# Splitting the FFN weight loads of the last attention turn into smaller transfers and moving the down-weight conversion later

A Trainium2 kernel in raw Bass, reviewed for correctness before it was run.

## The reference

~~~python
import numpy as np
import jax
import jax.numpy as jnp
def _softmax(x, axis=-1):
    return jax.nn.softmax(x, axis=axis)
def _gelu(x):
    return jax.nn.gelu(x, approximate=True)
def _silu(x):
    return jax.nn.silu(x)
def _sigmoid(x):
    return jax.nn.sigmoid(x)
def _layernorm(x, axis=-1, eps=1e-05):
    m = jnp.mean(x, axis=axis, keepdims=True)
    v = jnp.var(x, axis=axis, keepdims=True)
    return (x - m) / jnp.sqrt(v + eps)
def _scatter_add(tgt, idx, src, axis=0):
    return tgt.at[idx].add(src)
def _segment_sum(src, seg, n):
    return jax.ops.segment_sum(src, seg, n)
kernel_name = 'mk_sandwich_d1_jaxref_r4_e963f2'
def setup_inputs(seed: int=0):
    np.random.seed(seed)
    _w = jnp.asarray
    def _L0_attn_setup():
        import jax, jax.numpy as jnp
        import numpy as np
        NUM_HEADS = 32
        HIDDEN = 512
        HEAD_DIM = HIDDEN // NUM_HEADS
        BATCH = 2
        SEQ = 512
        STD = 0.02
        def _split_heads(x):
            b, s, _ = x.shape
            return x.reshape(b, s, NUM_HEADS, HEAD_DIM).transpose(0, 2, 1, 3)
        key = jax.random.key(seed)
        ks = jax.random.split(key, 9)
        def w(k):
            return jax.random.normal(k, (HIDDEN, HIDDEN), dtype=jnp.float32) * STD
        return {'hidden_states': jax.random.normal(ks[0], (BATCH, SEQ, HIDDEN), dtype=jnp.float32), 'Wq': w(ks[1]), 'bq': jnp.zeros((HIDDEN,), jnp.float32), 'Wk': w(ks[2]), 'bk': jnp.zeros((HIDDEN,), jnp.float32), 'Wv': w(ks[3]), 'bv': jnp.zeros((HIDDEN,), jnp.float32), 'Wo': w(ks[4]), 'bo': jnp.zeros((HIDDEN,), jnp.float32)}
    _L0_attn_in = _L0_attn_setup()
    def _L0_ffn_setup():
        import jax, jax.numpy as jnp
        import numpy as np
        B, S, H, I = (1, 64, 512, 1536)
        def _quantized_matmul(x, w, scale):
            wq = w.astype(jnp.float8_e4m3fn).astype(x.dtype)
            y = jnp.einsum('bsi,io->bso', x, wq)
            return y * scale
        key = jax.random.key(seed)
        ks = jax.random.split(key, 7)
        return {'x': jax.random.normal(ks[0], (B, S, H), dtype=jnp.float32), 'gate_w': jax.random.normal(ks[1], (H, I), dtype=jnp.float32) * 0.02, 'up_w': jax.random.normal(ks[2], (H, I), dtype=jnp.float32) * 0.02, 'down_w': jax.random.normal(ks[3], (I, H), dtype=jnp.float32) * 0.02, 'gate_scale': jax.random.uniform(ks[4], (I,), dtype=jnp.float32, minval=0.5, maxval=1.5), 'up_scale': jax.random.uniform(ks[5], (I,), dtype=jnp.float32, minval=0.5, maxval=1.5), 'down_scale': jax.random.uniform(ks[6], (H,), dtype=jnp.float32, minval=0.5, maxval=1.5)}
    _L0_ffn_in = _L0_ffn_setup()
    _d = {'L0_attn_hidden_states': _L0_attn_in['hidden_states'], 'L0_attn_Wq': _L0_attn_in['Wq'], 'L0_attn_bq': _L0_attn_in['bq'], 'L0_attn_Wk': _L0_attn_in['Wk'], 'L0_attn_bk': _L0_attn_in['bk'], 'L0_attn_Wv': _L0_attn_in['Wv'], 'L0_attn_bv': _L0_attn_in['bv'], 'L0_attn_Wo': _L0_attn_in['Wo'], 'L0_attn_bo': _L0_attn_in['bo'], 'L0_ffn_gate_w': _L0_ffn_in['gate_w'], 'L0_ffn_up_w': _L0_ffn_in['up_w'], 'L0_ffn_down_w': _L0_ffn_in['down_w'], 'L0_ffn_gate_scale': _L0_ffn_in['gate_scale'], 'L0_ffn_up_scale': _L0_ffn_in['up_scale'], 'L0_ffn_down_scale': _L0_ffn_in['down_scale']}
    _x0 = _d['L0_attn_hidden_states']
    _d['L0_attn_hidden_states'] = jax.random.normal(jax.random.fold_in(jax.random.key(seed), 1), (8, 512, 512), dtype=_x0.dtype)
    del _x0
    return _d
def reference(L0_attn_hidden_states, L0_attn_Wq, L0_attn_bq, L0_attn_Wk, L0_attn_bk, L0_attn_Wv, L0_attn_bv, L0_attn_Wo, L0_attn_bo, L0_ffn_gate_w, L0_ffn_up_w, L0_ffn_down_w, L0_ffn_gate_scale, L0_ffn_up_scale, L0_ffn_down_scale):
    def _L0_attn_ref(hidden_states, Wq, bq, Wk, bk, Wv, bv, Wo, bo):
        import jax, jax.numpy as jnp
        import numpy as np
        NUM_HEADS = 32
        HIDDEN = 512
        HEAD_DIM = HIDDEN // NUM_HEADS
        BATCH = 2
        SEQ = 512
        STD = 0.02
        def _split_heads(x):
            b, s, _ = x.shape
            return x.reshape(b, s, NUM_HEADS, HEAD_DIM).transpose(0, 2, 1, 3)
        scale = 1.0 / jnp.sqrt(jnp.float32(HEAD_DIM))
        q = _split_heads(hidden_states @ Wq + bq)
        k = _split_heads(hidden_states @ Wk + bk)
        v = _split_heads(hidden_states @ Wv + bv)
        scores = jnp.einsum('bhqd,bhkd->bhqk', q, k) * scale
        probs = jax.nn.softmax(scores, axis=-1)
        ctx = jnp.einsum('bhqk,bhkd->bhqd', probs, v)
        b, h, s, d = ctx.shape
        ctx = ctx.transpose(0, 2, 1, 3).reshape(b, s, h * d)
        return ctx @ Wo + bo
    def _L0_ffn_ref(x, gate_w, up_w, down_w, gate_scale, up_scale, down_scale):
        import jax, jax.numpy as jnp
        import numpy as np
        B, S, H, I = (1, 64, 512, 1536)
        def _quantized_matmul(x, w, scale):
            wq = w.astype(jnp.float8_e4m3fn).astype(x.dtype)
            y = jnp.einsum('bsi,io->bso', x, wq)
            return y * scale
        gate = jax.nn.silu(_quantized_matmul(x, gate_w, gate_scale))
        up = _quantized_matmul(x, up_w, up_scale)
        fuse = gate * up
        return _quantized_matmul(fuse, down_w, down_scale)
    x = L0_attn_hidden_states
    x = x + _layernorm(_L0_attn_ref(_layernorm(x, axis=-1), L0_attn_Wq, L0_attn_bq, L0_attn_Wk, L0_attn_bk, L0_attn_Wv, L0_attn_bv, L0_attn_Wo, L0_attn_bo), axis=-1)
    x = x + _layernorm(_L0_ffn_ref(_layernorm(x, axis=-1), L0_ffn_gate_w, L0_ffn_up_w, L0_ffn_down_w, L0_ffn_gate_scale, L0_ffn_up_scale, L0_ffn_down_scale), axis=-1)
    return x
_drawn_inputs = setup_inputs
def setup_inputs(seed=0):
    import zlib
    import numpy as np
    out = dict(_drawn_inputs(seed))
    spreads = {'L0_attn_bq': (0.0, 0.8),
     'L0_attn_bk': (0.0, 0.8),
     'L0_attn_bv': (0.0, 0.1),
     'L0_attn_bo': (0.0, 0.1)}
    factors = {'L0_attn_Wq': 2.875, 'L0_attn_Wk': 2.825}
    for name, (base, spread) in spreads.items():
        noise = np.random.default_rng([zlib.crc32(name.encode()), seed]).standard_normal(out[name].shape)
        drawn = base * np.exp(spread * noise) if base else spread * noise
        out[name] = jnp.asarray(drawn.astype(out[name].dtype))
    for name, factor in factors.items():
        out[name] = (out[name] * factor).astype(out[name].dtype)
    return out
~~~

## The kernel before

This version passed the check below.

Parts that the change does not touch are left out, as marked.

~~~python
from contextlib import ExitStack
import concourse.bass as bass
from concourse import mybir
F32 = mybir.dt.float32
F32R = mybir.dt.float32r
F16 = mybir.dt.float16
BF16 = mybir.dt.bfloat16
I32 = mybir.dt.int32
ALU = mybir.AluOpType
ACT = mybir.ActivationFunctionType
AX = mybir.AxisListType
P = 128
NH = 32
D = 16
GH = 4
EPS = 1e-5
SETS = 4
LEAD = 28
RING = 3
UNIT = 4096.0
IDENT, SUMS, STACKS_CLEAR, ONES, CONSTS = 2, 5, 7, 8, 8
PRODUCTS = ((0, 0), (0, 1), (1, 0))
FILL = (1 + 2 * len(PRODUCTS)) * 16
PARTS = 2
MAXROWS = PARTS * 16
AGGR = 7
# ... lines 27 to 38 left out
def layer(nc, x, Wq, bq, Wk, bk, Wv, bv, Wo, bo, gate_w, up_w, down_w, gate_s, up_s, down_s, out):
    with ExitStack() as ctx:
        B, S, H = x.shape
        middle = nc.dram_tensor("middle_rows", [B + 1, S, H], F32, kind="Internal").ap()
        ident = ctx.enter_context(nc.sbuf_tensor("ident", [P, P], F32))
# ... lines 44 to 49 left out
def ffn_tiles(nc, ctx, B, S, H, I):
    T = S // P
    KC = H // P
    F = I // P
    sb = lambda name, shape, dt=F32: ctx.enter_context(nc.sbuf_tensor(name, shape, dt))
    ps = lambda name, shape: ctx.enter_context(nc.psum_tensor(name, shape, F32))
    sem = lambda name: ctx.enter_context(nc.semaphore(name))
# ... lines 57 to 91 left out
def attention_pass(nc, ctx, block, ident, x, Wq, bq, Wk, bk, Wv, bv, Wo, bo, ffn_weights, ffn_scales, middle):
    B, S, H = x.shape
    T = S // P
    KC = H // P
    G = NH // GH
    O = G // 2
    STEPS = G * T
    turns = ExitStack()
    sb = lambda name, shape, dt=F32: turns.enter_context(nc.sbuf_tensor(name, shape, dt))
    keep = lambda name, shape, dt=F32: ctx.enter_context(nc.sbuf_tensor(name, shape, dt, side="right"))
    ps = lambda name, shape: turns.enter_context(nc.psum_tensor(name, shape, F32))
    sem = lambda name: ctx.enter_context(nc.semaphore(name))
# ... lines 104 to 140 left out
    side = ps("side", [P, S])
    w_in = {n: sem(f"w{n}_in") for n in "qkvo"}
    b_in = sem("biases_in")
    w_split = sem("w_split")
# ... lines 145 to 194 left out
    MAXIMA = NH * T
# ... lines 196 to 204 left out
    def rot_step(b, n):
# ... lines 206 to 211 left out
        if XT0 <= n < XT0 + T and b < B - 1:
            out.append((("x", n - XT0), b + 1))
        if n >= STEPS - T and b == B - 1:
            out.append((("f", n - STEPS + T), b))
        return out
    rot_order = [(("x", t), 0) for t in range(T)] + list(rot_start(0, LEAD)) + [e for b in range(B) for n in range(STEPS) for e in rot_step(b, n)]
    rot_at = {e: p for p, e in enumerate(rot_order)}
    def probs_free(s):
# ... lines 220 to 228 left out
    NEXT = 17
    side_ends = {n: (what, i) for n, (what, i, _, last) in side_steps.items() if last == KC}
    side_items = ahead + [i for n, i in sorted(side_ends.items()) if i not in ahead]
    side_order = [(i, n) for n in range(B) for i in side_items if n > 0 or i[0] != "o"]
    side_at = {e: p for p, e in enumerate(side_order)}
    SIDES = len(side_order)
    START_BANKS = (side, cps, work[2])
# ... lines 236 to 248 left out
    def slots(g):
        s = g % SETS
        return slice(s * 2, s * 2 + 2)
    RAW_AT, MAGIC_AT, SUM_AT, BIG_AT, ROUND_AT, STORE_AT = (
        (1, 6, 11, 20, 26), (2, 7, 12, 22, 27), (3, 8, 13, 23, 28), (4, 9, 14, 24, 29), (5, 11, 15, 25, 30), (6, 12, 16, 26, 31))
    gate_w, up_w, down_w = ffn_weights
    I = gate_w.shape[1]
    gate_d = nc.dram_tensor("gate_rounded", [H, I], F16, kind="Internal").ap()
    up_d = nc.dram_tensor("up_rounded", [H, I], F16, kind="Internal").ap()
    down_d = nc.dram_tensor("down_rounded", [I, H], F16, kind="Internal").ap()
    w_raw, w_magic = shift[:], shift_bits[:].bitcast(F32)
    w_out = factor[:, 0, 0:H // 2].bitcast(F16)
    jobs = [(w[c * P:c * P + P, q * H:q * H + H], d[c * P:c * P + P, q * H:q * H + H])
            for q in range(I // H) for c in range(KC) for w, d in ((gate_w, gate_d), (up_w, up_d))]
    jobs += [(down_w[f * P:f * P + P, :], down_d[f * P:f * P + P, :]) for f in range(I // P)]
    raw_in = sem("w_raw_in")
    power = sem("w_power_ready")
    magic = sem("w_magic_ready")
    summed = sem("w_summed")
    rounded = sem("w_rounded_ready")
    big = sem("w_overflow_ready")
    not_number = sem("w_not_number_ready")
    quant = sem("w_quantised")
    quant_out = sem("w_quantised_out")
    def job_at(steps, b, n):
        j = b * len(steps) + steps.index(n) if n in steps else len(jobs)
        return j if j < len(jobs) else None
    turns.close()
    ffn = ffn_tiles(nc, ctx, B, S, H, I)
    XS = 1024.0
    shared = Shared()
    shared.ffn, shared.minus_half, shared.XS = ffn, minus_half, XS
    shared.side_free, shared.side_items = side_free, SIDES + T
    shared.rot_free, shared.rot_full, shared.rot_items = rot_free, rot_full, len(rot_order)
    shared.rows_out = rows_out
    @block.sync
    def _(sp):
        def load_weight(n, W, slot):
            dst = probs[:, slot]
            if n == "o":
                v = W.rearrange("(o e j d) n -> j e d o n", o=O, e=2, j=GH)
                for j in range(GH):
                    for e in range(2):
                        lo = 32 * j + D * e
                        sp.dma_start(dst[lo:lo + D, :, :], v[j, e]).then_inc(w_in[n], 16)
            else:
                sp.dma_start(dst, W.rearrange("(c p) n -> p c n", p=P)).then_inc(w_in[n], 16)
        def load_x(n):
            sp.dma_start(x_rows[:], x[n % B].rearrange("(t p) h -> p t h", p=P)).then_inc(x_in, 16)
        load_x(0)
        for i, bias in enumerate((bq, bk)):
            sp.dma_start(b_row[:, i, :], bias.rearrange("(a n) -> a n", a=1)).then_inc(b_rows_in, 16)
        load_weight("q", Wq, 0)
        load_weight("k", Wk, 1)
        sp.dma_start(bv_rows[:], bv.partition_broadcast(P)).then_inc(b_in, 16)
        sp.dma_start(bo_rows[:], bo.partition_broadcast(P)).then_inc(b_in, 16)
        sp.wait_ge(const_a, STACKS_CLEAR)
        sp.wait_ge(k_clear, 1)
        for r in range(PARTS):
            sp.dma_start(k_st[3 + 4 * r:P:64, :, :], q_st[2 * r:2 * r + 2, :, :]).then_inc(units_in, 16)
        sp.wait_ge(b_scaled, 2 * O)
# ... lines 310 to 314 left out
        def fill(n, g):
            half = slice(64 * (g % 2), 64 * (g % 2) + 64)
            sp.dma_start(q_st[3:P:4, slots(g), :], zeros[:]).then_inc(stack_in[g % SETS], 16)
            sp.wait_ge(side_free, side_at[("q", g // 2), n] + 1)
            for r, (part, _) in enumerate(PRODUCTS):
                sp.dma_start(q_st[r:P:4, slots(g), :], qkT[half, part, :]).then_inc(stack_in[g % SETS], 16)
            sp.wait_ge(side_free, side_at[("k", g // 2), n] + 1)
            for r, (_, part) in enumerate(PRODUCTS):
                sp.dma_start(k_st[r:P:4, slots(g), :], qkT[half, 2 + part, :]).then_inc(stack_in[g % SETS], 16)
        def max_rows(n, g):
            sp.wait_ge(rot_free, rot_at[("t", g), n] + 1)
# ... lines 326 to 342 left out
        def turn(b, last):
            for n in range(STEPS):
                if n % T == 0:
                    later, g = divmod(n // T + SETS - 1, G)
                    if b + later < B:
                        if b * STEPS + n:
                            sp.wait_ge(st_full, GH * (b * STEPS + n))
                        fill(b + later, g)
                if n % T == 1:
                    later, g = divmod(n // T + 1, G)
                    if b + later < B:
                        max_rows(b + later, g)
                if n == 6 and b:
                    load_residual(b, 0)
                    load_residual(b, 1)
                if n == 23 and b:
                    load_residual(b, 2)
                    load_residual(b, 3)
                    send_rows(b, 0)
                    send_rows(b, 1)
                if n == 27 and b:
                    send_rows(b, 2)
                    send_rows(b, 3)
                j = job_at(RAW_AT, b, n)
                if j is not None:
                    if j:
                        sp.wait_ge(quant, j)
                    sp.dma_start(w_raw, jobs[j][0]).then_inc(raw_in, 16)
                j = job_at(STORE_AT, b, n)
                if j is not None:
                    sp.wait_ge(quant, j + 1)
                    sp.dma_start(jobs[j][1], w_out).then_inc(quant_out, 16)
                if n == 14 and last:
                    sp.wait_ge(side_free, side_at[("k", KC - 1), b] + 1)
                    sp.wait_ge(rot_free, rot_at[("x", T - 1), b] + 1)
                    sp.wait_ge(rows_out, T * 16)
                    sp.dma_start(ffn.x_rows[:], middle[1].rearrange("(t p) h -> p t h", p=P)).then_inc(ffn.x_in, 16)
                    sp.wait_ge(quant_out, len(jobs) * 16)
                    sp.dma_start(ffn.gate_q[:], gate_d.rearrange("(c p) i -> p c i", p=P)).then_inc(ffn.w_in["gate"], 16)
                    sp.dma_start(ffn.up_q[:], up_d.rearrange("(c p) i -> p c i", p=P)).then_inc(ffn.w_in["up"], 16)
                    gate_s, up_s, down_s = ffn_scales
                    sp.dma_start(ffn.gs_in[:], gate_s.rearrange("(f p) -> p f", p=P), allow_slow_non_contiguous=True).then_inc(ffn.s_in, 16)
                    sp.dma_start(ffn.us_in[:], up_s.rearrange("(f p) -> p f", p=P), allow_slow_non_contiguous=True).then_inc(ffn.s_in, 16)
                    sp.dma_start(ffn.ds_rows[:], down_s.partition_broadcast(P)).then_inc(ffn.s_in, 16)
                    sp.dma_start(ffn.down_in[:], down_d.rearrange("(f p) h -> p f h", p=P)).then_inc(ffn.w_in["down"], 16)
                if n == 18 and b + 2 < B:
                    sp.wait_ge(rot_full, rot_at[("x", T - 1), b + 1] + 1)
                    load_x(b + 2)
        for b in range(0, B - 1):
            turn(b, False)
        turn(B - 1, True)
        load_residual(B, 0)
        load_residual(B, 1)
        def last_rows():
            for t in range(T):
                if t < T - 2:
                    load_residual(B, t + 2)
                send_rows(B, t)
            sp.wait_ge(rows_out, B * T * 16)
        shared.last_rows = last_rows
    @block.gpsimd
    def _(pool):
        def inverse_std(name, n):
            a = norms[name]
            pool.wait_ge(ln_step[name], (n + 1) * AGGR)
            pool.tensor_tensor(a["rstd"][:], a["varpe"][:], minus_half[:], ALU.pow).then_inc(ln_rstd[name], 1)
            pool.wait_ge(ln_rstd[name], n + 1)
            pool.tensor_tensor(a["offset"][:], a["mean"][:], a["rstd"][:], ALU.mult).then_inc(ln_offset[name], 1)
        pool.memset(ident[:], 0.0).then_inc(const_a, 1)
        pool.wait_ge(const_a, 1)
        pool.affine_select(out=ident[:], in_=ident[:], compare_op=ALU.not_equal, fill=1.0, base=0,
                           pattern=[[-1, P]], channel_multiplier=1).then_inc(const_a, 1)
        pool.memset(minus_half[:], -0.5).then_inc(const_a, 1)
        pool.memset(two[:], 2.0).then_inc(const_a, 1)
        pool.memset(ones[:].bitcast(F32), 1.0).then_inc(const_a, 1)
# ... lines 418 to 454 left out
        for i in range(2):
            for o in range(O):
                row, by = (a.rearrange("p (g u e d) -> p g e d u", g=2, u=2, e=2)
                           for a in (b_row[0:1, i, o * P:o * P + P], factor[0:1, i, o * P:o * P + P].bitcast(F32)))
                dst = b_turned[:, i, :].rearrange("p (g e d u o) -> p o g e d u", g=2, e=2, u=2, o=O)[:, o]
                pool.tensor_tensor(dst, row, by, ALU.mult).then_inc(b_scaled, 1)
        for c in range(KC):
            pool.wait_ge(w_high, 3 * KC + c + 1)
            pool.tensor_tensor(w_l["o"][:, c, :], probs[:, 1, c, :], w_h["o"][:, c, :].bitcast(F32), ALU.subtract).then_inc(o_low, 1)
        pool.wait_ge(const_a, CONSTS)
        def turn(b, last):
            for n in range(STEPS):
                if n == 1 and b:
                    times_reciprocal(b * O - 1, O - 1)
                if n == 2 and b:
                    normalise(b * O - 1, O - 1, None)
                if n == 5 and not last:
                    inverse_std("in", b + 1)
                if n == 10:
# ... lines 474 to 488 left out
                if n == 26:
                    times_reciprocal(b * O + 2, 2)
                if n == (28 if last else 27):
                    normalise(b * O + 2, 2, None)
                j = job_at(SUM_AT, b, n)
# ... lines 494 to 496 left out
                if j is not None:
                    weight_round(j)
                if last and n == 27:
                    pool.wait_ge(ffn.ln_step["in"], AGGR)
                    pool.tensor_tensor(ffn.norms["in"]["rstd"][:], ffn.norms["in"]["varpe"][:], minus_half[:], ALU.pow).then_inc(ffn.ln_rstd["in"], 1)
# ... lines 502 to 509 left out
    def _(act):
        act.sem_inc(p_full, PROBS0)
        act.preload_act_table_set("natural_log_exp_and_others")
        def squares(n):
            i = "qk".index(n)
            act.wait_ge(w_in[n], 16)
            for c in range(KC):
                act.activation((cT_h, cT_l)[i][:, c, :], probs[:, i, c, :], ACT.Square).then_inc(squared, 1)
        def weight_high(n):
            i = "qkvo".index(n)
            if n in "vo":
                act.wait_ge(w_in[n], 128 if n == "o" else 16)
            for c in range(KC):
                src, dst = probs[:, i % 2, c, :], w_h[n][:, c, :]
                if n in "qk":
                    act.wait_ge((q_scaled, k_scaled)[i], c + 1)
                    src = src.rearrange("p (a u e d) -> p a e d u", u=2, e=2, d=D)
                    dst = dst.rearrange("p (a e d u) -> p a e d u", u=2, e=2, d=D)
                act.copy(dst, src).then_inc(w_high, 1)
        def side_high(n, item, at):
            what, i = item
# ... lines 531 to 539 left out
            part = 2 * "qk".index(what)
            act.activation(qkT[:, part, :], bank[:], ACT.Identity, bias=b_qk[:, part // 2, i:i + 1]).then_inc(qk_h, 1)
        def turned_high(n, t):
            p = rot_at[("x", t), n]
            act.wait_ge(rot_full, p + 1)
            act.copy(xT_h[:, :, t * P:t * P + P], rot[p % RING][:].rearrange("p (c t) -> p c t", c=KC)).then_inc(xTh, 1)
        def normalise(name, rows, done, n, t):
            act.wait_ge(ln_offset[name], n + 1)
            act.activation(rows[:, t, :], rows[:, t, :], ACT.Identity, bias=norms[name]["offset"][:, t:t + 1],
                           scale=norms[name]["rstd"][:, t:t + 1]).then_inc(done, 1)
        def contexts_even(b, o):
            act.wait_ge(pv_done, PV0 + b * STEPS + (2 * o + 1) * T)
            if b * O + o > 1:
                act.wait_ge(c_l, b * O + o - 1)
# ... lines 554 to 583 left out
        act.wait_ge(const_a, CONSTS)
        def turn(b, last):
            for n in range(STEPS):
                g, c = divmod(n, T)
# ... lines 588 to 597 left out
                if n in (11, 21, 28 if last else 27):
                    o = n // 8 - 1
                    refine(b * O + o, o)
                act.wait_ge(pv_done, PV0 + b * STEPS + n - 1)
                for j in range(GH):
                    act.wait_ge(st_full, b * (GH * STEPS) + GH * n + j + 1)
                    act.activation(probs[:, n % 2, j, :], work[(b * (GH * STEPS) + GH * n + j) % RING][:], ACT.Exp, scale=float(D) ** -0.5).then_inc(p_full, 1)
                if XT0 <= n < XT0 + T and not last:
                    turned_high(b + 1, n - XT0)
# ... lines 607 to 627 left out
    def _(dve):
# ... lines 629 to 634 left out
        def weight_low(n):
            i = "qkvo".index(n)
            for c in range(KC):
                dve.wait_ge(w_high, i * KC + c + 1)
                src, high, dst = probs[:, i % 2, c, :], w_h[n][:, c, :].bitcast(F32), w_l[n][:, c, :]
                if n in "qk":
                    src = src.rearrange("p (a u e d) -> p a e d u", u=2, e=2, d=D)
                    high, dst = (a.rearrange("p (a e d u) -> p a e d u", u=2, e=2, d=D) for a in (high, dst))
                last = dve.tensor_tensor(dst, src, high, ALU.subtract)
            last.then_inc(w_split, 1)
        def stats(name, rows, t):
            dve.bn_stats(norms[name]["stats"][:, t, :], rows[:, t, :]).then_inc(ln_stat[name], 1)
        def moments(name, n):
            a = norms[name]
            aggregate(dve, n, T, H, a["stats"], a["mean"], a["spread"], a["varpe"], ln_stat[name], ln_step[name], -0.5)
        def normalise(name, rows, done, n, t):
            if t == 0:
                dve.wait_ge(ln_rstd[name], n + 1)
            dve.tensor_scalar(rows[:, t, :], rows[:, t, :], norms[name]["mean"][:, t:t + 1],
                              norms[name]["rstd"][:, t:t + 1], ALU.add, ALU.mult).then_inc(done, 1)
        def take(n, item):
# ... lines 656 to 658 left out
            if what == "v":
                dve.wait_ge(side_full, at + 1)
                if n > 0 or i == T - 1:
                    dve.wait_ge(pv_done, PV0 + n * STEPS + i - T + 1)
                for e in range(2):
                    dst = v_one[:, i].rearrange("p (a e j) w -> p e a j w", e=2, j=GH)[:, e, :, :, e * D:e * D + D]
                    src, bias = (a.rearrange("p (a e j d) -> p e a j d", e=2, j=GH, d=D)[:, e] for a in (bank[:], bv_rows[:]))
                    dve.tensor_tensor(dst, src, bias, ALU.add).then_inc((v_half, side_free)[e], 1)
            elif what == "o":
                take_out(at, n, i)
            else:
                k = (n * O + i) * 2 + "qk".index(what)
                part = 2 * "qk".index(what)
                dve.wait_ge(qk_h, k + 1)
                dve.scalar_tensor_tensor(qkT[:, part + 1, :], bank[:], b_qk[:, part // 2, i:i + 1], qkT[:, part, :],
                                         ALU.add, ALU.subtract).then_inc(side_free, 1)
        def take_out(at, n, t):
# ... lines 676 to 679 left out
        def reduce_maxima(n, item):
# ... lines 681 to 687 left out
            elif item[0] == "x":
                toks = slice(item[1] * P, item[1] * P + P)
                dve.wait_ge(xTh, n * T + item[1] + 1)
                dve.tensor_tensor(xT_l[:, :, toks], bank[:].rearrange("p (c t) -> p c t", c=KC),
                                  xT_h[:, :, toks].bitcast(F32), ALU.subtract).then_inc(rot_free, 1)
            elif item[0] == "f":
                toks = slice(item[1] * P, item[1] * P + P)
                dve.wait_ge(ffn.xTh, item[1] + 1)
                dve.scalar_tensor_tensor(ffn.xT_l[:, :, toks], bank[:].rearrange("p (c t) -> p c t", c=KC), XS,
                                         ffn.xT_h[:, :, toks], ALU.mult, ALU.subtract).then_inc(rot_free, 1)
            else:
                g = item[1]
                rows = bank[0:GH * T, 0:P]
                dve.wait_ge(rot_full, p + 1)
                dve.wait_ge(m_in[g % 2], MAX0 + (n * (G // 2) + g // 2) * MAXROWS)
                dve.tensor_scalar(max_part[:, g % 2, 0, :], rows, 1.0 / UNIT, None, ALU.mult).then_inc(max_step, 1)
                dve.wait_ge(max_step, n * G + g + 1)
                dve.scalar_tensor_tensor(max_part[:, g % 2, 1, :], rows, 1.0 / UNIT, max_part[:, g % 2, 0, :],
                                         ALU.mult, ALU.subtract).then_inc(rot_free, 1)
        def denominators_odd(b, o):
            k = b * O + o
            dve.wait_ge(pv_done, PV0 + b * STEPS + (2 * o + 2) * T)
            dve.wait_ge(c0_out, (k + 1) * 2)
            dve.scalar_tensor_tensor(den[:, o % 2, :], cps[:], half_mask[:, 0:1], den[:, o % 2, :], ALU.mult, ALU.add).then_inc(c1_out, 1)
# ... lines 712 to 737 left out
        def reductions(lo, hi):
            for part, n in rot_start(lo, hi):
                reduce_maxima(n, part)
        channel_factors()
        for t in range(T):
# ... lines 743 to 745 left out
        take(0, ("q", 0))
        take(0, ("k", 0))
        weight_low("v")
        reductions(0, 5)
        take(0, ("q", 1))
        take(0, ("k", 1))
        dve.wait_ge(b_in, 64)
        dve.wait_ge(const_a, ONES)
        take(0, ("v", 0))
        reductions(5, 10)
        take(0, ("v", 1))
        reductions(10, 16)
        take(0, ("v", 2))
        reductions(16, LEAD)
        dve.wait_ge(const_a, CONSTS)
        def first_rows():
            a = ffn.norms["in"]
            dve.wait_ge(ffn.x_in, 16)
            for t in range(T):
                dve.bn_stats(a["stats"][:, t, :], ffn.x_rows[:, t, :]).then_inc(ffn.ln_stat["in"], 1)
            aggregate(dve, 0, T, H, a["stats"], a["mean"], a["spread"], a["varpe"], ffn.ln_stat["in"], ffn.ln_step["in"])
            dve.wait_ge(ffn.s_in, 48)
            dve.tensor_scalar(ffn.gs[:], ffn.gs_in[:], 1.0 / XS, None, ALU.mult).then_inc(ffn.s_ready, 1)
            dve.tensor_scalar(ffn.us[:], ffn.us_in[:], 1.0 / XS, None, ALU.mult).then_inc(ffn.s_ready, 1)
        def turn(b, last):
            for n in range(STEPS):
                items = rot_step(b, n)
                before = side_end(b, n - 1)
                if last and n == 26:
                    first_rows()
                if last and n == 24:
                    dve.wait_ge(ffn.w_in["down"], 16)
                    for f in range(ffn.F):
                        dve.tensor_copy(ffn.down_q[:, f, :], ffn.down_in[:, f, :]).then_inc(ffn.down_ready, 1)
                if last and n == 27:
                    dve.wait_ge(ffn.ln_rstd["in"], 1)
                    for t in range(T):
                        dve.tensor_scalar(ffn.x_rows[:, t, :], ffn.x_rows[:, t, :], ffn.norms["in"]["mean"][:, t:t + 1],
                                          ffn.norms["in"]["rstd"][:, t:t + 1], ALU.subtract, ALU.mult).then_inc(ffn.xn_ready, 1)
                for k, (item, of) in enumerate(items):
                    reduce_maxima(of, item)
                    if k == 0 and before:
                        take(before[1], before[0])
                    if k == 1 and before and before[0][0] == "o":
                        dve.wait_ge(side_free, side_at[before] + 1)
                        stats("out", y, before[0][1])
                    if n in (1, 2) and k in (1, 2) and not last:
                        t = 2 * (n - 1) + k - 1
                        if t == 0:
                            dve.wait_ge(x_in, (b + 2) * 16)
                        stats("in", x_rows, t)
                    if n == 3 and k == 1 and not last:
                        moments("in", b + 1)
                    if n == 18 and k == 1 and b:
                        moments("out", b - 1)
                    if n % 8 == 0 and n and k == 1:
                        denominators_odd(b, n // 8 - 1)
                    if n % 8 == 0 and n and k == 2:
                        contexts_odd(b, n // 8 - 1)
                    if n % 8 == 1 and n > 1 and k == 0:
                        shuffle(n // 8 - 1)
                j = job_at(MAGIC_AT, b, n)
                if j is not None:
                    dve.wait_ge(raw_in, (j + 1) * 16)
                    dve.tensor_scalar(w_magic.bitcast(I32), w_raw.bitcast(I32), 0x7F800000, None, ALU.bitwise_and).then_inc(power, 1)
                    dve.wait_ge(power, j + 1)
                    dve.tensor_scalar(w_magic, w_magic, 2.0 ** -6, 1.5 * 2.0 ** 20, ALU.max, ALU.mult).then_inc(magic, 1)
            if not last:
                take(b + 1, ("v", 2))
            denominators_odd(b, O - 1)
            contexts_odd(b, O - 1)
            shuffle(O - 1)
        for b in range(0, B - 1):
            turn(b, False)
        turn(B - 1, True)
        def last_out():
            for t in range(T):
                take_out(SIDES + t, B, t)
                dve.wait_ge(side_free, SIDES + t + 1)
                stats("out", y, t)
            moments("out", B - 1)
        def last_normalise():
            for t in range(T):
                normalise("out", y, yn_ready, B - 1, t)
        shared.last_out = last_out
        shared.last_normalise = last_normalise
    @block.tensor
    def _(pe):
        pe.sem_inc(pv_done, PV0)
        pe.wait_ge(const_a, IDENT)
        def product(out, left, right, first, last):
            for i, (a, c) in enumerate(((0, 0), (1, 0), (0, 1))):
                mm = pe.matmul(out, left[a], right[c], start=first and i == 0, stop=last and i == 2)
            return mm
        def side_piece(at, n, item, c):
# ... lines 841 to 846 left out
            if c == 0 and item == ("q", 0):
                pe.wait_ge(rot_free, rot_at[("x", T - 1), n] + 1)
            toks = slice(i * P, i * P + P)
            if what in "qk":
                mm = product(bank[:], (w_h[what][:, c, toks], w_l[what][:, c, toks]),
# ... lines 852 to 862 left out
        def rot_item(n, item):
# ... lines 864 to 867 left out
            if item[0] == "s":
# ... lines 869 to 871 left out
                s = (g % SETS) * 2 + j // 2
                half = slice(64 * (j % 2), 64 * (j % 2) + 64)
                mm = pe.matmul(bank[:], q_st[half, s, qc * P:qc * P + P], k_st[half, s, :], start=True, stop=True)
            elif item[0] in "xf":
                rows = x_rows if item[0] == "x" else ffn.x_rows
                if item[0] == "x":
                    pe.wait_ge(xn_ready, n * T + item[1] + 1)
                else:
                    pe.wait_ge(ffn.xn_ready, item[1] + 1)
                for c in range(KC):
                    mm = pe.transpose(bank[:, c * P:c * P + P], rows[:, item[1], c * P:c * P + P], ident[:])
            else:
                g = item[1]
# ... lines 885 to 887 left out
        def score(b, n, j):
            g, c = divmod(n, T)
            i = b * (GH * STEPS) + GH * n + j
            if c == 0 and j == 0:
                pe.wait_ge(m_in[g % 2], MAX0 + (b * (G // 2) + g // 2 + 1) * MAXROWS)
            pe.wait_ge(p_full, probs_free(i))
            s = (g % SETS) * 2 + j // 2
            half = slice(64 * (j % 2), 64 * (j % 2) + 64)
            mm = pe.matmul(work[i % RING][:], k_st[half, s, c * P:c * P + P], q_st[half, s, :], start=True, stop=True)
            mm.then_inc(st_full, 1)
        def contexts(b, n):
            g, c = divmod(n, T)
            pe.wait_ge(p_full, PROBS0 + (b * STEPS + n + 1) * GH)
            if g == 0:
                pe.wait_ge(side_free, side_at[("v", c), b] + 1)
# ... lines 903 to 918 left out
        def maxima_products(lo, hi):
            for part, n in rot_start(lo, hi):
                rot_item(n, part)
        pe.wait_ge(const_a, SUMS)
        pe.wait_ge(b_squared, 1)
# ... lines 924 to 942 left out
        pe.wait_ge(const_a, CONSTS)
        def turn(b, last):
            for n in range(STEPS):
                items = rot_step(b, n)
# ... lines 947 to 971 left out
def ffn_pass(nc, ctx, block, shared, ident, middle, out):
    B, S, H = out.shape
    T = S // P
    KC = H // P
    XS = shared.XS
    f = shared.ffn
    F = f.F
# ... lines 979 to 983 left out
    sem = lambda name: ctx.enter_context(nc.semaphore(name))
# ... lines 985 to 1042 left out
    def _(act):
# ... lines 1044 to 1047 left out
        def batch(b, first):
            for f in range(F):
                k = b * F + f
                act.wait_ge(gu_full, k * 2 + 1)
                act.activation(gate[:, f % 2, :], ring[:, f % 2, 0, :], ACT.Silu, scale=gs[:, f:f + 1]).then_inc(silu, 1)
                act.wait_ge(fused, k + 1)
                if not first or f >= 2:
# ... lines 1055 to 1064 left out
    def _(dve):
        def stats(name, rows, n):
            for t in range(T):
                if name == "out":
                    dve.wait_ge(y_ready, n * T + t + 1)
                dve.bn_stats(norms[name]["stats"][:, t, :], rows[:, t, :]).then_inc(ln_stat[name], 1)
        def moments(name, n):
            a = norms[name]
            aggregate(dve, n, T, H, a["stats"], a["mean"], a["spread"], a["varpe"], ln_stat[name], ln_step[name])
        def normalise(name, rows, done, n):
            dve.wait_ge(ln_rstd[name], n + 1)
            for t in range(T):
                dve.tensor_scalar(rows[:, t, :], rows[:, t, :], norms[name]["mean"][:, t:t + 1],
                                  norms[name]["rstd"][:, t:t + 1], ALU.subtract, ALU.mult).then_inc(done, 1)
        def add_residual(n):
# ... lines 1080 to 1088 left out
        def batch(b, first):
            for f in range(F):
# ... lines 1091 to 1110 left out
                if not first or f >= 2:
                    dve.wait_ge(fl, k - 1)
                dve.scalar_tensor_tensor(fuse[:, f % 2, :], ring[:, f % 2, 1, :], us[:, f:f + 1], gate[:, f % 2, :],
                                         ALU.mult, ALU.mult).then_inc(fused, 1)
            if b < B - 1:
                x_low(b + 1)
            dve.wait_ge(down_done, (b + 1) * F)
            if not first:
                dve.wait_ge(rows_out, b * T * 16)
            for t in range(T):
                dve.tensor_tensor(y[:, t, :], acc[:, t, :], ds_rows[:], ALU.mult).then_inc(y_ready, 1)
        batch(0, True)
        for b in range(1, B):
            batch(b, False)
        stats("out", y, B - 1)
        moments("out", B - 1)
        normalise("out", y, yn_ready, B - 1)
        add_residual(B - 1)
    @block.tensor
    def _(pe):
        def transposes(n, half):
            if half == 0:
                pe.wait_ge(xn_ready, (n + 1) * T)
            pe.wait_ge(fused, n * F - 1 + half)
            for c in (2 * half, 2 * half + 1):
                for t in range(T):
                    mm = pe.transpose(ring[:, half, c % 2, t * P:t * P + P], x_rows[:, t, c * P:c * P + P], ident[:])
                mm.then_inc(xT_full, 1)
        def gate_up(b, f, first):
            k = b * F + f
            if first and f == 0:
                pe.wait_ge(w_in["gate"], 16)
                pe.wait_ge(w_in["up"], 16)
                pe.wait_ge(shared.rot_free, shared.rot_items)
            elif f == 0:
                pe.wait_ge(xTl, b * KC)
            elif f >= 2:
                pe.wait_ge(fused, k - 1)
            for w, weight in enumerate((gate_q, up_q)):
                for c in range(KC):
                    for i, part in enumerate((xT_h, xT_l)):
                        mm = pe.matmul(ring[:, f % 2, w, :], weight[:, c, f * P:f * P + P], part[:, c, :],
                                       start=(c == 0 and i == 0), stop=(c == KC - 1 and i == 1))
                mm.then_inc(gu_full, 1)
        def down(b, f, first):
            if first and f == 0:
                pe.wait_ge(f_down_ready, F)
                pe.wait_ge(shared.side_free, shared.side_items)
            elif f == 0:
                pe.wait_ge(y_ready, b * T)
            pe.wait_ge(fl, b * F + f + 1)
            for t in range(T):
                toks = slice(t * P, t * P + P)
                for i, part in enumerate((fuse_h, fuse_l)):
                    mm = pe.matmul(acc[:, t, :], part[:, f % 2, toks], down_q[:, f, :],
                                   start=(f == 0 and i == 0), stop=(f == F - 1 and i == 1))
            mm.then_inc(down_done, 1)
        def batch(b, first):
            for f in range(F):
                gate_up(b, f, first)
                if first and f == 2:
                    shared.last_blocks()
                if first and f >= 2:
                    down(b, f - 2, first)
                if not first and 0 < f < F - 1:
                    down(b, f - 1, first)
            if b < B - 1:
                transposes(b + 1, 0)
            down(b, F - 2, first)
            if b < B - 1:
                transposes(b + 1, 1)
            down(b, F - 1, first)
        batch(0, True)
        for b in range(1, B):
            batch(b, False)
_INS = ['L0_attn_hidden_states', 'L0_attn_Wq', 'L0_attn_bq', 'L0_attn_Wk', 'L0_attn_bk', 'L0_attn_Wv', 'L0_attn_bv',
        'L0_attn_Wo', 'L0_attn_bo', 'L0_ffn_gate_w', 'L0_ffn_up_w', 'L0_ffn_down_w', 'L0_ffn_gate_scale',
        'L0_ffn_up_scale', 'L0_ffn_down_scale']
def kernel(**inputs):
# ... lines 1190 to 1194 left out
    for name in _INS:
        a = np.ascontiguousarray(inputs[name])
        arrays[f"in_{name}"] = a
        args.append(nc.dram_tensor(f"in_{name}", a.shape, mybir.dt.from_np(a.dtype), kind="ExternalInput").ap())
    shape = inputs[_INS[0]].shape
    out = nc.dram_tensor("out_rows", shape, F32, kind="ExternalOutput").ap()
# ... lines 1201 to 1204 left out
~~~

## The change

The last attention turn prefetches the FFN weights. This version issues `gate_q` and `up_q` as one DMA per 128-row block over steps 15 to 22, and `down_in` as four DMAs over steps 23 to 26, so that no single large transfer holds up the small, urgent ones on the queue. The conversion of `down_in` to `down_q` on the Vector engine is spread over the last four steps, three blocks each. Each group of copies starts once its quarter of the weight has arrived.

~~~diff
--- before.py
+++ after.py
@@ -275,8 +275,9 @@
         return j if j < len(jobs) else None
     turns.close()
     ffn = ffn_tiles(nc, ctx, B, S, H, I)
     XS = 1024.0
+    DOWN_PARTS = 4
     shared = Shared()
     shared.ffn, shared.minus_half, shared.XS = ffn, minus_half, XS
     shared.side_free, shared.side_items = side_free, SIDES + T
     shared.rot_free, shared.rot_full, shared.rot_items = rot_free, rot_full, len(rot_order)
@@ -377,15 +378,20 @@
                     sp.wait_ge(rot_free, rot_at[("x", T - 1), b] + 1)
                     sp.wait_ge(rows_out, T * 16)
                     sp.dma_start(ffn.x_rows[:], middle[1].rearrange("(t p) h -> p t h", p=P)).then_inc(ffn.x_in, 16)
                     sp.wait_ge(quant_out, len(jobs) * 16)
-                    sp.dma_start(ffn.gate_q[:], gate_d.rearrange("(c p) i -> p c i", p=P)).then_inc(ffn.w_in["gate"], 16)
-                    sp.dma_start(ffn.up_q[:], up_d.rearrange("(c p) i -> p c i", p=P)).then_inc(ffn.w_in["up"], 16)
                     gate_s, up_s, down_s = ffn_scales
                     sp.dma_start(ffn.gs_in[:], gate_s.rearrange("(f p) -> p f", p=P), allow_slow_non_contiguous=True).then_inc(ffn.s_in, 16)
                     sp.dma_start(ffn.us_in[:], up_s.rearrange("(f p) -> p f", p=P), allow_slow_non_contiguous=True).then_inc(ffn.s_in, 16)
                     sp.dma_start(ffn.ds_rows[:], down_s.partition_broadcast(P)).then_inc(ffn.s_in, 16)
-                    sp.dma_start(ffn.down_in[:], down_d.rearrange("(f p) h -> p f h", p=P)).then_inc(ffn.w_in["down"], 16)
+                if last and 15 <= n < 15 + 2 * KC:
+                    name, c = ("gate", "up")[(n - 15) // KC], (n - 15) % KC
+                    rows, dst = ((gate_d, ffn.gate_q), (up_d, ffn.up_q))[(n - 15) // KC]
+                    sp.dma_start(dst[:, c, :], rows[c * P:c * P + P, :]).then_inc(ffn.w_in[name], 16)
+                if last and 23 <= n < 23 + DOWN_PARTS:
+                    part = ffn.F // DOWN_PARTS
+                    blocks = slice((n - 23) * part, (n - 23) * part + part)
+                    sp.dma_start(ffn.down_in[:, blocks, :], down_d.rearrange("(f p) h -> p f h", p=P)[:, blocks, :]).then_inc(ffn.w_in["down"], 16)
                 if n == 18 and b + 2 < B:
                     sp.wait_ge(rot_full, rot_at[("x", T - 1), b + 1] + 1)
                     load_x(b + 2)
         for b in range(0, B - 1):
@@ -772,12 +778,8 @@
                 items = rot_step(b, n)
                 before = side_end(b, n - 1)
                 if last and n == 26:
                     first_rows()
-                if last and n == 24:
-                    dve.wait_ge(ffn.w_in["down"], 16)
-                    for f in range(ffn.F):
-                        dve.tensor_copy(ffn.down_q[:, f, :], ffn.down_in[:, f, :]).then_inc(ffn.down_ready, 1)
                 if last and n == 27:
                     dve.wait_ge(ffn.ln_rstd["in"], 1)
                     for t in range(T):
                         dve.tensor_scalar(ffn.x_rows[:, t, :], ffn.x_rows[:, t, :], ffn.norms["in"]["mean"][:, t:t + 1],
@@ -803,8 +805,13 @@
                     if n % 8 == 0 and n and k == 2:
                         contexts_odd(b, n // 8 - 1)
                     if n % 8 == 1 and n > 1 and k == 0:
                         shuffle(n // 8 - 1)
+                if last and n >= STEPS - DOWN_PARTS:
+                    part, i = ffn.F // DOWN_PARTS, n - STEPS + DOWN_PARTS
+                    dve.wait_ge(ffn.w_in["down"], (i + 1) * 16)
+                    for f in range(i * part, (i + 1) * part):
+                        dve.tensor_copy(ffn.down_q[:, f, :], ffn.down_in[:, f, :]).then_inc(ffn.down_ready, 1)
                 j = job_at(MAGIC_AT, b, n)
                 if j is not None:
                     dve.wait_ge(raw_in, (j + 1) * 16)
                     dve.tensor_scalar(w_magic.bitcast(I32), w_raw.bitcast(I32), 0x7F800000, None, ALU.bitwise_and).then_inc(power, 1)
@@ -1138,10 +1145,10 @@
                 mm.then_inc(xT_full, 1)
         def gate_up(b, f, first):
             k = b * F + f
             if first and f == 0:
-                pe.wait_ge(w_in["gate"], 16)
-                pe.wait_ge(w_in["up"], 16)
+                pe.wait_ge(w_in["gate"], KC * 16)
+                pe.wait_ge(w_in["up"], KC * 16)
                 pe.wait_ge(shared.rot_free, shared.rot_items)
             elif f == 0:
                 pe.wait_ge(xTl, b * KC)
             elif f >= 2:
~~~

## The check

The check is the build for the chip, then a run in the instruction-level simulator with its race detector on. The run must end, and the outputs must be finite and agree with the reference within bounds. The ways it can end:

A. it passes
B. a data race: two accesses to the same memory (SBUF, PSUM or DRAM) that nothing orders, a PSUM bank conflict among them
C. a semaphore race: a wait that different increments can meet, or an increment or clear that is not ordered with a wait and can change what the wait sees
D. deadlock or hang: instructions wait on each other for ever, whether the build finds the cycle, the simulator stops, or the run times out
E. NaN or inf turns up in an output or on the way
F. wrong values: finite, but they differ from the reference by more than the check allows
G. a read of memory that was never written or still holds another tile's data, or an access out of bounds
H. the build refuses the kernel: no space, an operand or instruction that the hardware rules do not allow, or a check of the builder such as low-precision accumulation
I. the chip stops the program with an error

## The review, before the run

**Sizes.** H = 512, I = 1536 and S = 512, so KC = 4, T = 4, F = 12, STEPS = 32 and B = 8. `DOWN_PARTS = 4` divides F into parts of three blocks.

**Gate and up loads.** Steps 15–18 load gate blocks 0–3 and steps 19–22 load up blocks 0–3. `dst[:, c, :]` and `rows[c * P:c * P + P, :]` are both [128, 1536], the same layout as the old `"(c p) i -> p c i"`. Each semaphore collects 4 × 16 = 64, and the only visible wait is `pe.wait_ge(w_in["gate"], KC * 16)`, likewise for up. That is the full count, so completion order does not matter. Safe.

**Source order in DRAM.** `sp.wait_ge(quant_out, len(jobs) * 16)` stays at step 14, ahead of every moved load on the same queue. All 36 stores have landed by then: job 35 is stored at step 6 of turn 7. Safe.

**Reused SBUF.** The loads still follow the step-14 waits on `side_free`, `rot_free` and `rows_out`, and they only move later. The copies into `down_q` also move later. They now come after `ffn.xn_ready` and partly after the last `rot_free`. That would matter if `down_in` or `down_q` shared bytes with another FFN tile, such as `ffn.xT_h` or `gate`. The `ffn_tiles` body is not shown, but its `sb` makes separate allocations. Small risk.

**Coverage of down.** Steps 23–26 load blocks 0–2, 3–5, 6–8 and 9–11. Steps 28–31 copy the same ranges. `down_ready` still reaches 12 for `pe.wait_ge(f_down_ready, F)`. Shapes and values are unchanged.

**Deadlock.** DVE step 28 needs SP to have passed step 23, and step 31 needs SP step 26. Between these SP meets `max_rows(7, 7)` at step 25, which PE already needs for the scores of step 28, and the residual and row traffic of step 23. No visible cycle goes back to the new DVE waits.

**Down semaphore: the place that deserves least trust.** All four partial loads use `.then_inc(ffn.w_in["down"], 16)`. SP never waits on that semaphore between them. The `rot_free` wait in `max_rows` and the step-23 waits say nothing about an earlier down load having finished. All four transfers can therefore be in flight together.

DVE then waits `dve.wait_ge(ffn.w_in["down"], (i + 1) * 16)`, that is 16, 32, 48 and 64. Only 64 names a unique set of increments. The value 16 can be met by sixteen increments drawn from parts 0, 1, 2 and 3 while part 0 is incomplete. The first copy then reads `down_in[:, 0:3, :]`, which may still be arriving. The same holds at 32 and 48.

The Trainium skill's page "DMA: Bandwidth & Descriptors" states that a transfer's engines finish independently, that the same issuing engine gives no FIFO completion, and that each in-flight slot needs its own semaphore.

The few steps between issue and wait make a wrong value unlikely in a simulated run, but elapsed time is not an ordering edge for a race detector. The old code waited for the only down load. Visible multi-DMA code waits for whole groups (`b_in` at 64, `s_in` at 48, `w_in["o"]` at 128) or splits the semaphore (`m_in[g % 2]`, `stack_in[g % SETS]`). The new intermediate waits depart from that.

A repair would be one semaphore per part, or a wait for 64 before the first copy. If the detector reports the memory conflict instead of the ambiguous wait, the same line fails as a data race. If it treats one queue's completions as ordered, the version passes.

**Numerics.** The same conversions run on the same data. No concern.

Chances: A 17%, B 11%, C 66%, D 2%, E 0.5%, F 1%, G 1%, H 1%, I 0.5%.

Forecast: C

## The result

The version failed with a semaphore race.

~~~text
SemaphoreRace: DVE (I-8661) waits for semaphore $175 down_weights_in >= 16, which can be met by SP (I-1170) (incremented it to 16) and also by SP (I-1176) (incremented it to 64): on hardware the wait may pass after either.
~~~

## The repair

A later version passed the same check. Against the failing version:

~~~diff
--- before.py
+++ after.py
@@ -802,19 +802,19 @@
                         moments("out", b - 1)
                     if n % 8 == 0 and n and k == 1:
                         denominators_odd(b, n // 8 - 1)
                     if n % 8 == 0 and n and k == 2:
                         contexts_odd(b, n // 8 - 1)
                     if n % 8 == 1 and n > 1 and k == 0:
                         shuffle(n // 8 - 1)
                 if last and n >= STEPS - DOWN_PARTS:
                     part, i = ffn.F // DOWN_PARTS, n - STEPS + DOWN_PARTS
-                    dve.wait_ge(ffn.w_in["down"], (i + 1) * 16)
+                    dve.wait_ge(ffn.w_in["down"], DOWN_PARTS * 16)
                     for f in range(i * part, (i + 1) * part):
                         dve.tensor_copy(ffn.down_q[:, f, :], ffn.down_in[:, f, :]).then_inc(ffn.down_ready, 1)
                 j = job_at(MAGIC_AT, b, n)
                 if j is not None:
                     dve.wait_ge(raw_in, (j + 1) * 16)
                     dve.tensor_scalar(w_magic.bitcast(I32), w_raw.bitcast(I32), 0x7F800000, None, ALU.bitwise_and).then_inc(power, 1)
                     dve.wait_ge(power, j + 1)
                     dve.tensor_scalar(w_magic, w_magic, 2.0 ** -6, 1.5 * 2.0 ** 20, ALU.max, ALU.mult).then_inc(magic, 1)
             if not last:
~~~

## Why

The fault is the pairing of four loads on one semaphore with waits for part of their total. At steps 23 to 26 of the last turn, SP issues `sp.dma_start(ffn.down_in[:, blocks, :], ...)`, each ending in `.then_inc(ffn.w_in["down"], 16)`. At steps 28 to 31, DVE issues `dve.wait_ge(ffn.w_in["down"], (i + 1) * 16)`, that is for 16, 32, 48 and 64.

SP never waits on `down` between the loads. Between part 0 and part 3 the visible SP code has only `max_rows`, whose shown line waits on `rot_free`. So all four loads may be in flight together. Four times 16 gives 64, so 64 needs every increment. Each smaller value can be made up of increments from any of the four.

The message shows this for the first wait. Only i = 0 asks for `>= 16`, so I-8661 is the wait at step 28. I-1170 brought the count to 16 and I-1176 to 64. With four loads of 16 these are the first and the last increments of the run. On another run increments of several of the four loads, the last included, could land before part 0 is complete and meet the same wait. DVE would then copy `ffn.down_in[:, f, :]` for f = 0 to 2 while part 0 may still be arriving.

The order in which SP issues the loads does not help. Completion is not first in, first out, even on one issuing engine. The version before had one down load and one wait for 16. There 16 was the full total and had only one source.

The repair changes one line: `dve.wait_ge(ffn.w_in["down"], DOWN_PARTS * 16)`. The wait at step 28 now passes only at 64, when all four parts have landed. The three later waits ask for a value already reached and could be dropped (not run). This is a cure and not a silenced check, because no copy can start before its bytes are complete. It gives up starting each group of copies when its own quarter arrives. The copies stay spread over four steps.

The later version passed with that line alone changed, so the rest of the change is cleared for this check. The gate and up loads share a semaphore in the same way, four loads each, but their waits were changed to the full `KC * 16`. The move of the loads to later steps, the `blocks` slices and the move of the copies to the end of the turn were all kept in the version that passed.

To keep the early start, one semaphore per part, each waited for at 16, would also name one load per wait (not run). The message names only the wait for 16. It does not show whether the waits for 32 and 48 would have been reported too, though the same arithmetic applies to them. Nor does it show that any stale value was read in the simulator.

## On a chip

Yes, it could do harm: a wait for 16 can pass on increments from several parts, and `tensor_copy` could then put old bytes into `down_q` and spoil the down product without an error. This rests on the Trainium skill's page "DMA: Bandwidth & Descriptors", which reports stale data on trn2 when two DMAs in flight shared one semaphore. How often it would happen here, with the last load issued at step 26 of SP's loop and the first wait at step 28 of DVE's, is shown nowhere.

## The review in hindsight

The review named the line, the mechanism and the letter. The deciding step was to set the waits against the total: "Only 64 names a unique set of increments". It came with the check that "SP never waits on that semaphore between them." Those two facts together make the fault, since either SP waiting for each load before issuing the next (not run) or a wait for the full count would have removed it.

It also kept the gate and up loads apart from the down loads correctly: four loads on one semaphore are safe there because the wait is for `KC * 16`. Of its two proposed repairs, the wait for 64 before the first copy is in effect what the later version did and passed with. The semaphore per part was not run.

It rightly refused to count the steps between issue and wait as an ordering. The simulated increments did reach 16 first through I-1170, and the check still objected.

## What to carry to other kernels

When one DMA is split into several on one semaphore, compute the total and look at every wait: with all parts in flight, only the full total says that any given part has landed. A wait for k × 16 below the total is sound only if the issuer holds back the later parts until the earlier ones are in; otherwise wait for the full total or use one semaphore per part. For the increments of DMAs in flight together, the order of issue on one engine and the time between issue and wait do not count as ordering.
